# A change to a kernel

A Trainium2 kernel in Tile for eight cores. Each change is traced through the code before it is run; then its result is given, and at the end why.

## The inputs

From the reference program:

~~~python
kernel_name = 'mk_cond_seq_d2_seqx_r4_63f1ce'
~~~

The reference program's inputs, by name, type and shape, before any split over the cores:

~~~text
x: bfloat16 [64, 64, 256]
cond_256: bfloat16 [64, 64]
L0_cond_attn_gamma_w: bfloat16 [256, 64]
L0_cond_attn_beta_w: bfloat16 [256, 64]
L0_cond_W_q: bfloat16 [256, 256]
L0_cond_W_k: bfloat16 [256, 256]
L0_cond_W_v: bfloat16 [256, 256]
L0_cond_W_o: bfloat16 [256, 256]
L0_cond_attn_alpha_w: bfloat16 [256, 64]
L0_cond_ffn_gamma_w: bfloat16 [256, 64]
L0_cond_ffn_beta_w: bfloat16 [256, 64]
L0_cond_gate_w: bfloat16 [1024, 256]
L0_cond_hidden_w: bfloat16 [1024, 256]
L0_cond_out_w: bfloat16 [256, 1024]
L0_cond_out_b: bfloat16 [256]
L0_cond_ffn_alpha_w: bfloat16 [256, 64]
L1_cond_weight: bfloat16 [256]
L1_cond_bias: bfloat16 [256]
L1_cond_lin_w: bfloat16 [256, 64]
L1_cond_lin_b: bfloat16 [256]
~~~

## The kernel

This version passes the check below.

~~~python
import numpy as np
import ml_dtypes
import concourse.bass as bass
from concourse import mybir
from concourse.libnrt import PhysicalAddress, get_dma_mask_from_physical, logical_to_physical_core_id
BF = mybir.dt.bfloat16
F32 = mybir.dt.float32
ALU = mybir.AluOpType
ACTF = mybir.ActivationFunctionType
AX = mybir.AxisListType
ALL = ("core_a", "core_b", "hbm")
def input_shard_spec():
    return {"x": (ALL, None, None), "cond_256": (ALL, None)}
def kernel(tc, ins, outs):
    nc = tc.nc
    out = outs[0]
    pe, dve, act, pool, sp = nc.tensor, nc.vector, nc.scalar, nc.gpsimd, nc.sync
    id_d = nc.inline_tensor(np.eye(128, dtype=np.float32).astype(ml_dtypes.bfloat16), name="cident")
    msk = np.zeros((128, 2), np.float32)
    for p in range(128):
        msk[p, (p // 16) % 2] = 1.0
    msk_d = nc.inline_tensor(msk, name="cmsk")
    with (
        tc.sbuf_pool(name="w", bufs=1) as W,
        tc.sbuf_pool(name="act", bufs=1) as A,
        tc.sbuf_pool(name="tmp", bufs=2) as T,
        tc.psum_pool(name="pss", bufs=4) as PSS,
        tc.psum_pool(name="psm", bufs=2) as PA,
        tc.psum_pool(name="psf", bufs=2) as PB,
    ):
        PH = ((PA, "pa"), (PB, "pb"))
        def ptile(h, shape, dt_, name):
            return PH[h][0].tile(shape, dt_, tag=PH[h][1], name=name)
        x_sb = A.tile([128, 4, 256], BF, name="x_sb")
        xv = ins["x"][:, :, :].rearrange("b l d -> (b l) d").rearrange("(t p) d -> p t d", p=128)
        idt = W.tile([128, 128], BF, name="idt")
        ident = idt[:, :]
        cond2 = W.tile([8, 2, 64], BF, name="cond2")
        wc = W.tile([128, 2, 8, 64], BF, name="wc")
        mk = W.tile([128, 2], F32, name="mk")
        wnat = {}
        cnames = ["L0_cond_attn_gamma_w", "L0_cond_attn_beta_w", "L0_cond_attn_alpha_w", "L0_cond_ffn_gamma_w",
                  "L0_cond_ffn_beta_w", "L0_cond_ffn_alpha_w", "L1_cond_lin_w"]
        def ld_c(eng, i):
            eng.dma_start(out=wc[:, :, i, :], in_=ins[cnames[i]][:, :].rearrange("(c p) t -> p c t", p=128))
        def ld_w(eng, n, rows_, cols):
            wnat[n] = W.tile([128, rows_ // 128, cols], BF, name=n)
            eng.dma_start(out=wnat[n][:], in_=ins[n][:, :].rearrange("(c p) d -> p c d", p=128))
        act.dma_start(out=cond2[:], in_=ins["cond_256"][:, None, :].to_broadcast([8, 2, 64]))
        sp.dma_start(out=x_sb[:, 0:2, :], in_=xv[:, 0:2, :])
        act.dma_start(out=idt[:], in_=id_d[:, :])
        ld_c(sp, 0)
        ld_c(act, 1)
        ld_w(sp, "L0_cond_W_q", 256, 256)
        act.dma_start(out=mk[:], in_=msk_d[:, :])
        ld_w(act, "L0_cond_W_k", 256, 256)
        ld_w(sp, "L0_cond_W_v", 256, 256)
        sp.dma_start(out=x_sb[:, 2:4, :], in_=xv[:, 2:4, :])
        ld_c(act, 2)
        ld_w(sp, "L0_cond_W_o", 256, 256)
        ld_c(act, 3)
        ld_w(sp, "L0_cond_gate_w", 1024, 256)
        ld_c(act, 4)
        ld_w(act, "L0_cond_hidden_w", 1024, 256)
        ld_w(sp, "L0_cond_out_w", 256, 1024)
        ld_c(act, 5)
        ld_c(act, 6)
        rows = W.tile([1, 2, 256], BF, name="rows")
        wb = W.tile([128, 2, 256], BF, name="wb")
        pool.dma_start(out=rows[:, 0, :], in_=ins["L0_cond_out_b"][None, :])
        pool.dma_start(out=rows[:, 1, :], in_=ins["L1_cond_lin_b"][None, :])
        pool.dma_start(out=wb[:, 0, :], in_=ins["L1_cond_weight"][:].partition_broadcast(128))
        pool.dma_start(out=wb[:, 1, :], in_=ins["L1_cond_bias"][:].partition_broadcast(128))
        one1 = W.tile([1, 128], BF, name="one1")
        nhalf = W.tile([128, 4], F32, name="nhalf")
        pool.memset(nhalf[:], -0.5)
        epsc = W.tile([128, 2, 4], F32, name="epsc")
        pool.memset(epsc[:, 0, :], 1e-6)
        pool.memset(epsc[:, 1, :], 1e-5)
        pool.memset(one1[:], 1.0)
        vbd = A.tile([128, 8, 8, 34], BF, name="vbd")
        pool.memset(vbd[:], 0.0)
        pool.memset(vbd[0:64, :, :, 32:33], 1.0)
        pool.memset(vbd[64:128, :, :, 33:34], 1.0)
        def evac(o, i, e):
            if e == "d":
                dve.tensor_copy(out=o, in_=i)
            else:
                act.copy(out=o, in_=i)
        p = ptile(1, [128, 8], F32, "p_t")
        pe.matmul(p[:], lhsT=cond2[:].rearrange("p a b -> p (a b)"), rhs=idt[0:8, 0:8], start=True, stop=True)
        tT = W.tile([128, 512], BF, name="tT")
        dve.tensor_copy(out=tT[:].rearrange("p (b l) -> p b l", b=8), in_=p[:, :, None].to_broadcast([128, 8, 64]))
        wcT = W.tile([128, 4, 256], BF, name="wcT")
        def cond_pair(pr, e):
            p = ptile(1, [128, 256], BF, "p_wc")
            k = 128 if pr < 3 else 64
            for c in range(2):
                pe.transpose(p[0:k, c * 128:(c + 1) * 128],
                             wc[:, c, 2 * pr:2 * pr + k // 64, :].rearrange("p a b -> p (a b)"), ident)
            evac(wcT[0:k, pr, :], p[0:k, :], e)
        def cw(i):
            h = i % 2
            return wcT[h * 64:(h + 1) * 64, i // 2, :], tT[h * 64:(h + 1) * 64, :]
        nat = {}
        def make_nat(key, i, h, e):
            w_, t_ = cw(i)
            if h == 0:
                nat[key] = A.tile([128, 4, 256], BF, name="nat_" + key)
            p = ptile(1, [128, 2, 256], F32, "p_nat")
            for j in range(2):
                t = 2 * h + j
                pe.matmul(p[:, j, :], lhsT=t_[:, t * 128:(t + 1) * 128], rhs=w_, start=True, stop=True)
            evac(nat[key][:, 2 * h:2 * h + 2, :], p[:], e)
        def transpose_w(dst, src_blocks, engs):
            n = len(src_blocks)
            for k, s in enumerate(range(0, n, 8)):
                m = min(8, n - s)
                p = ptile(1, [128, 1024], BF, "p_wt")
                for j in range(m):
                    pe.transpose(p[:, j * 128:(j + 1) * 128], src_blocks[s + j], ident)
                evac(dst[:, s * 128:(s + m) * 128], p[:, :m * 128], engs[k % len(engs)])
        wT = {}
        def make_qkv(n, e):
            wT[n] = W.tile([128, 2, 256], BF, name=n + "T")
            transpose_w(wT[n][:].rearrange("p a b -> p (a b)"),
                        [wnat[n][:, oc, kc * 128:(kc + 1) * 128] for kc in range(2) for oc in range(2)], e)
        cond_pair(0, "d")
        make_nat("g1", 0, 0, "d")
        make_qkv("L0_cond_W_q", "a")
        make_qkv("L0_cond_W_k", "d")
        make_qkv("L0_cond_W_v", "a")
        make_nat("g1", 0, 1, "d")
        woT = W.tile([128, 2, 256], BF, name="woT")
        gT = W.tile([128, 2, 1024], BF, name="gT")
        uT = W.tile([128, 2, 1024], BF, name="uT")
        owT = W.tile([128, 8, 256], BF, name="owT")
        W2 = W.tile([128, 256], BF, name="W2")
        Cb = W.tile([128, 256], F32, name="Cb")
        B2 = A.tile([128, 4, 256], F32, name="B2")
        tar = A.tile([128, 4, 256], F32, name="tar")
        wop = W.tile([128, 2, 2, 4, 2, 16], BF, name="wop")
        def setup_wo():
            cond_pair(1, "a")
            for oc in range(2):
                for c in range(2):
                    pool.tensor_copy(out=wop[:, oc, :, :, c, :],
                                     in_=wnat["L0_cond_W_o"][:, oc, c * 128:(c + 1) * 128].rearrange("p (r h d) -> p h r d", r=4, h=2, d=16))
            make_nat("a1", 2, 0, "a")
            transpose_w(woT[:].rearrange("p a b -> p (a b)"),
                        [wop[:, oc, h2].rearrange("p r c d -> p (r c d)") for h2 in range(2) for oc in range(2)], "a")
            make_nat("a1", 2, 1, "a")
        def setup_gu():
            cond_pair(2, "d")
            make_nat("g2", 3, 0, "a")
            transpose_w(gT[:].rearrange("p a b -> p (a b)"),
                        [wnat["L0_cond_gate_w"][:, oc, kc * 128:(kc + 1) * 128] for kc in range(2) for oc in range(8)], "da")
            transpose_w(uT[:].rearrange("p a b -> p (a b)"),
                        [wnat["L0_cond_hidden_w"][:, oc, kc * 128:(kc + 1) * 128] for kc in range(2) for oc in range(8)], "da")
            make_nat("g2", 3, 1, "a")
        def setup_ow():
            transpose_w(owT[:].rearrange("p a b -> p (a b)"),
                        [wnat["L0_cond_out_w"][:, oc, kc * 128:(kc + 1) * 128] for kc in range(8) for oc in range(2)], "da")
            make_nat("a2", 5, 0, "a")
            make_nat("a2", 5, 1, "a")
        def setup_fin():
            cond_pair(3, "d")
            pool.tensor_tensor(out=W2[:], in0=wb[:, 0, :], in1=wb[:, 0, :], op=ALU.mult)
            pool.tensor_tensor(out=Cb[:], in0=wb[:, 0, :], in1=wb[:, 1, :], op=ALU.mult)
            pool.tensor_tensor(out=Cb[:], in0=Cb[:], in1=wb[:, 1, :], op=ALU.add)
            w_, t_ = cw(6)
            for h in range(2):
                p = ptile(1, [128, 2, 256], F32, "p_tar")
                for j in range(2):
                    pe.matmul(p[:, j, :], lhsT=one1[:], rhs=rows[:, 1, :], start=j == 0, stop=False, skip_group_check=True)
                for j in range(2):
                    t = 2 * h + j
                    pe.matmul(p[:, j, :], lhsT=t_[:, t * 128:(t + 1) * 128], rhs=w_, start=False, stop=True, skip_group_check=True)
                act.activation(out=tar[:, 2 * h:2 * h + 2, :], in_=p[:], func=ACTF.Tanh)
                for t in (2 * h, 2 * h + 1):
                    pool.tensor_tensor(out=tar[:, t, :], in0=tar[:, t, :], in1=wb[:, 0, :], op=ALU.mult)
                    pool.tensor_tensor(out=B2[:, t, :], in0=tar[:, t, :], in1=Cb[:], op=ALU.add)
        def rstd_of(ms, n, eps, key):
            r = T.tile([128, n], F32, tag="r" + key, name="r")
            me = T.tile([128, n], F32, tag="me" + key, name="me")
            pool.tensor_tensor(out=me[:], in0=ms, in1=epsc[:, eps, :n], op=ALU.add)
            pool.tensor_tensor(out=r[:], in0=me[:], in1=nhalf[:, :n], op=ALU.pow)
            return r
        def ada_norm(hf, src, tiles, gkey, bi, dst, key, e):
            n = len(tiles)
            ss = T.tile([128, n], F32, tag="ss" + key, name="ss")
            for j, t in enumerate(tiles):
                sq = T.tile([128, 256], BF, tag="sq" + key, name="sq")
                act.activation(out=sq[:], in_=src(t), func=ACTF.Square, scale=0.0625, accum_out=ss[:, j:j + 1])
            r = rstd_of(ss[:], n, 0, key)
            hn = T.tile([128, n, 256], BF, tag="hn" + key, name="hn")
            w_, t_ = cw(bi)
            p = ptile(hf, [128, 2, n * 128], F32, "p_hT")
            for c in range(2):
                pe.matmul(p[:, c, :], lhsT=w_[:, c * 128:(c + 1) * 128], rhs=t_[:, tiles[0] * 128:tiles[0] * 128 + n * 128],
                          start=c == 0, stop=False, skip_group_check=True)
            for j, t in enumerate(tiles):
                dve.scalar_tensor_tensor(out=hn[:, j, :], in0=src(t), scalar=r[:, j:j + 1], in1=nat[gkey][:, t, :],
                                         op0=ALU.mult, op1=ALU.mult)
                for c in range(2):
                    pe.matmul(p[:, c, j * 128:(j + 1) * 128], lhsT=hn[:, j, c * 128:(c + 1) * 128], rhs=ident,
                              start=False, stop=True, skip_group_check=True)
            evac(dst, p[:], e)
        h1T = A.tile([128, 2, 512], BF, name="h1T")
        h2T = A.tile([128, 2, 512], BF, name="h2T")
        t1 = A.tile([128, 4, 256], BF, name="t1")
        actT = A.tile([128, 8, 512], BF, name="actT")
        res = A.tile([128, 4, 256], BF, name="res")
        x1p = {}
        def attention(hf):
            tiles = [2 * hf, 2 * hf + 1]
            tok = slice(hf * 256, hf * 256 + 256)
            ada_norm(hf, lambda t: x_sb[:, t, :], tiles, "g1", 1, h1T[:, :, tok], "a", "a")
            yield
            qb = T.tile([128, 2, 4, 2, 64], BF, tag="qb", name="qb")
            kT = T.tile([128, 2, 4, 64], BF, tag="kT", name="kT")
            p = ptile(hf, [128, 2, 4, 64], F32, "p_q")
            for c in range(2):
                for kc in range(2):
                    pe.matmul(p[:, c], lhsT=wT["L0_cond_W_q"][:, kc, c * 128:(c + 1) * 128], rhs=h1T[:, kc, tok],
                              start=kc == 0, stop=kc == 1)
            dve.tensor_scalar(out=qb[:, :, :, 0, :], in0=p[:], scalar1=mk[:, 0:1], scalar2=None, op0=ALU.mult)
            act.activation(out=qb[:, :, :, 1, :], in_=p[:], func=ACTF.Copy, scale=mk[:, 1:2])
            p = ptile(hf, [128, 2, 4, 64], F32, "p_k")
            for c in range(2):
                for kc in range(2):
                    pe.matmul(p[:, c], lhsT=wT["L0_cond_W_k"][:, kc, c * 128:(c + 1) * 128], rhs=h1T[:, kc, tok],
                              start=kc == 0, stop=kc == 1)
            evac(kT[:], p[:], "a")
            yield
            S = [PSS.tile([128, 4, 2, 64], F32, tag="s", name="S") for r in range(4)]
            for b in range(4):
                for c in range(2):
                    for r in range(4):
                        ps_ = slice(32 * r, 32 * r + 32)
                        pe.matmul(S[r][:, b, c, :], lhsT=qb[ps_, c, b].rearrange("p a b -> p (a b)"), rhs=kT[ps_, c, b, :],
                                  start=True, stop=True, tile_position=(32 * r, 0), skip_group_check=True)
            negM = T.tile([128, 4, 4, 2], BF, tag="negM", name="negM")
            PT = T.tile([128, 4, 4, 128], BF, tag="PT", name="PT")
            for r in range(4):
                dve.tensor_reduce(out=negM[:, r], in_=S[r][:], axis=AX.X, op=ALU.max, negate=True)
            p = ptile(hf, [128, 4, 128], F32, "p_v")
            for j in range(4):
                b = hf * 4 + j
                for kc in range(2):
                    for c in range(2):
                        pe.matmul(p[c * 64:(c + 1) * 64, j, :], lhsT=h1T[:, kc, b * 64:(b + 1) * 64],
                                  rhs=wT["L0_cond_W_v"][:, kc, c * 128:(c + 1) * 128], start=kc == 0, stop=kc == 1,
                                  skip_group_check=True)
            for c in range(2):
                evac(vbd[c * 64:(c + 1) * 64, hf * 4:hf * 4 + 4, :, c * 16:(c + 1) * 16],
                     p[c * 64:(c + 1) * 64].rearrange("p b (h d) -> p b h d", d=16), "a")
            yield
            for r in range(4):
                ST = PSS.tile([128, 4, 128], F32, tag="s", name="ST")
                ps_ = slice(32 * r, 32 * r + 32)
                for b in range(4):
                    for c in range(2):
                        pe.matmul(ST[c * 64:(c + 1) * 64, b, :], lhsT=kT[ps_, c, b, :],
                                  rhs=qb[ps_, c, b].rearrange("p a b -> p (a b)"),
                                  start=b == 0, stop=False, tile_position=(32 * r, 64 * c), skip_group_check=True)
                for b in range(4):
                    for c in range(2):
                        pe.matmul(ST[c * 64:(c + 1) * 64, b, :], lhsT=negM[:, r, b, c:c + 1].to_broadcast([128, 64]),
                                  rhs=ident, start=False, stop=b == 3, tile_position=(0, 64 * c), skip_group_check=True)
                act.activation(out=PT[:, r], in_=ST[:], func=ACTF.Exp, scale=0.25)
            yield
            OT = T.tile([128, 2, 4, 64], BF, tag="OT", name="OT")
            pT = ptile(hf, [128, 4, 128], BF, "p_ot")
            for j in range(2):
                pO = ptile(hf, [128, 2, 4, 34], F32, "p_o")
                for bb in range(2):
                    b = 2 * j + bb
                    for r in range(4):
                        for h2 in range(2):
                            pe.matmul(pO[64 * h2:64 * h2 + 64, bb, r, :], lhsT=PT[:, r, b, h2 * 64:(h2 + 1) * 64],
                                      rhs=vbd[:, hf * 4 + b, 2 * r + h2, :], start=True, stop=True, skip_group_check=True)
                R = T.tile([128, 2, 4, 2], F32, tag="R", name="R")
                dve.reciprocal(out=R[:], in_=pO[:, :, :, 32:34])
                On = T.tile([128, 2, 4, 2, 16], BF, tag="On", name="On")
                for bb in range(2):
                    dve.tensor_tensor(out=On[:, bb], in0=pO[:, bb, :, 0:32].rearrange("p r (c d) -> p r c d", c=2),
                                      in1=R[:, bb, :, :, None].to_broadcast([128, 4, 2, 16]), op=ALU.mult)
                for bb in range(2):
                    pe.transpose(pT[:, 2 * j + bb, :], On[:, bb].rearrange("p r c d -> p (r c d)"), ident)
            evac(OT[:], pT[:].rearrange("p b (h q) -> p h b q", h=2), "a")
            yield
            p = ptile(hf, [128, 2, 256], F32, "p_wo")
            for j in range(2):
                for h2 in range(2):
                    pe.matmul(p[:, j, :], lhsT=OT[:, h2, 2 * j:2 * j + 2, :].rearrange("p a b -> p (a b)"), rhs=woT[:, h2, :],
                              start=h2 == 0, stop=h2 == 1)
            ts = slice(tiles[0], tiles[0] + 2)
            dve.tensor_tensor(out=t1[:, ts, :], in0=p[:], in1=nat["a1"][:, ts, :], op=ALU.mult)
            q = ptile(hf, [128, 2, 256], F32, "x1p")
            pe.matmul(q[:], lhsT=ident, rhs=x_sb[:, ts, :], start=True, stop=False)
            pe.matmul(q[:], lhsT=ident, rhs=t1[:, ts, :], start=False, stop=True)
            x1p[hf] = q
            yield
            ada_norm(hf, lambda t: x1p[hf][:, t - 2 * hf, :], tiles, "g2", 4, h2T[:, :, tok], "f", "a")
        def ffn(hf):
            tiles = [2 * hf, 2 * hf + 1]
            ts = slice(tiles[0], tiles[0] + 2)
            tok = slice(hf * 256, hf * 256 + 256)
            for hp in range(4):
                pg = PSS.tile([128, 2, 256], F32, tag="s", name="p_g")
                pu = PSS.tile([128, 2, 256], F32, tag="s", name="p_u")
                for j in range(2):
                    hc = 2 * hp + j
                    for kc in range(2):
                        pe.matmul(pg[:, j, :], lhsT=gT[:, kc, hc * 128:(hc + 1) * 128], rhs=h2T[:, kc, tok], start=kc == 0, stop=kc == 1)
                    for kc in range(2):
                        pe.matmul(pu[:, j, :], lhsT=uT[:, kc, hc * 128:(hc + 1) * 128], rhs=h2T[:, kc, tok], start=kc == 0, stop=kc == 1)
                sg = T.tile([128, 2, 256], BF, tag="sg", name="sg")
                act.activation(out=sg[:], in_=pg[:], func=ACTF.Silu)
                dve.tensor_tensor(out=actT[:, 2 * hp:2 * hp + 2, tok], in0=pu[:], in1=sg[:], op=ALU.mult)
            yield
            py = ptile(hf, [128, 2, 256], F32, "p_y")
            for j in range(2):
                pe.matmul(py[:, j, :], lhsT=one1[:], rhs=rows[:, 0, :], start=j == 0, stop=False, skip_group_check=True)
            for hc in range(8):
                for j, t in enumerate(tiles):
                    pe.matmul(py[:, j, :], lhsT=actT[:, hc, t * 128:(t + 1) * 128], rhs=owT[:, hc, :], start=False, stop=hc == 7,
                              skip_group_check=True)
            t2 = T.tile([128, 2, 256], BF, tag="t2", name="t2")
            dve.tensor_tensor(out=t2[:], in0=py[:], in1=nat["a2"][:, ts, :], op=ALU.mult)
            y = ptile(hf, [128, 2, 256], F32, "p_yy")
            pe.matmul(y[:], lhsT=ident, rhs=x_sb[:, ts, :], start=True, stop=False)
            pe.matmul(y[:], lhsT=ident, rhs=t1[:, ts, :], start=False, stop=False)
            pe.matmul(y[:], lhsT=ident, rhs=t2[:], start=False, stop=True)
            mv = T.tile([128, 2, 2], F32, tag="mv", name="mv")
            for j in range(2):
                st = T.tile([128, 6], F32, tag="st", name="st")
                dve.bn_stats(out=st[:], in_=y[:, j, :])
                dve.bn_aggr(out=mv[:, j, :], in_=st[:])
            r = rstd_of(mv[:, :, 1], 2, 1, "l")
            for j, t in enumerate(tiles):
                z = T.tile([128, 256], F32, tag="z", name="z")
                dve.scalar_tensor_tensor(out=z[:], in0=y[:, j, :], scalar=mv[:, j, 0:1], in1=W2[:], op0=ALU.subtract, op1=ALU.mult)
                dve.scalar_tensor_tensor(out=res[:, t, :], in0=z[:], scalar=r[:, j:j + 1], in1=B2[:, t, :], op0=ALU.mult, op1=ALU.add)
        def run(*gens):
            live = list(gens)
            while live:
                live = [g for g in live if next(g, StopIteration) is not StopIteration]
        a0, a1, f0, f1 = attention(0), attention(1), ffn(0), ffn(1)
        def step(g):
            next(g, None)
        step(a0)
        step(a1)
        step(a0)
        step(a1)
        step(a0)
        setup_wo()
        step(a0)
        step(a1)
        step(a0)
        setup_gu()
        step(a1)
        step(a0)
        setup_ow()
        step(a1)
        step(a0)
        step(a1)
        setup_fin()
        step(f0)
        step(a1)
        every = A.tile([128, 2, 8, 512], BF, name="every")
        of = out[:, :, :].rearrange("b l d -> (b l) d").rearrange("(r h t p) d -> h p r t d", r=8, h=2, p=128)
        with tc.collective(replica_groups=[list(range(8))], shared_outs=[every[:]], sems=2) as cc:
            def gather(h):
                rh = res[:, 2 * h:2 * h + 2, :].rearrange("p t d -> p (t d)")
                for arm in tc.SwitchCoreId([mybir.EngineType.Pool, mybir.EngineType.SP]):
                    r = arm.logical % 8
                    phys = [logical_to_physical_core_id(arm.logical - r + k, arm.node_id_4, trn_type="TRN2") for k in range(8)]
                    if r:
                        pa = PhysicalAddress.from_phys(phys[0], node_id=arm.node_id_4)
                        cc.remote_dma(every[:, h, r, :], rh, remote_sem=cc.sems[h], pid=pa.pnc, routing_id=pa.rid,
                                      dma_engine_mask=get_dma_mask_from_physical(phys[r], phys[0]))
                    else:
                        if h == 0:
                            cc.wait_entry_barrier(synchronizes=[every[:]])
                        inc = sum(bin(get_dma_mask_from_physical(phys[k], phys[0])).count("1") for k in range(1, 8))
                        cc.wait_inc(cc.sems[h], inc, acquire=[every[:, h, 1:8, :]])
                        sp.dma_start(out=of[h, :, 0], in_=res[:, 2 * h:2 * h + 2, :])
                        for r0, r1 in ((1, 8),):
                            for t in range(2):
                                sp.dma_start(out=of[h, :, r0:r1, t], in_=every[:, h, r0:r1, t * 256:(t + 1) * 256])
            step(f0)
            gather(0)
            run(f1)
            gather(1)
~~~

## The check

Each version is built for the chip and then run in the instruction-level simulator with its race detector on. The run must end, and the outputs must be finite and agree with the reference within bounds. A version can fail by a data race, a semaphore race, a deadlock, NaN or inf, wrong values, a read of memory that it has not written, or a refusal by the build. The simulator fills memory that was never written with NaN and refuses most reads of bytes that still belong to an earlier tile. Tile gives a tile its slot at its first write; tiles of one tag take their slots in the order in which the code first writes them, while other ready work may be reordered; a deadlock over slots is found when the kernel is built.

## Change 1, to the kernel above

~~~diff
--- before.py
+++ after.py
@@ -24,6 +24,7 @@
         tc.sbuf_pool(name="w", bufs=1) as W,
         tc.sbuf_pool(name="act", bufs=1) as A,
         tc.sbuf_pool(name="tmp", bufs=2) as T,
+        tc.tile_pool(name="dr", bufs=1, space=bass.MemoryType.DRAM) as DR,
         tc.psum_pool(name="pss", bufs=4) as PSS,
         tc.psum_pool(name="psm", bufs=2) as PA,
         tc.psum_pool(name="psf", bufs=2) as PB,
@@ -46,42 +47,47 @@
         def ld_w(eng, n, rows_, cols):
             wnat[n] = W.tile([128, rows_ // 128, cols], BF, name=n)
             eng.dma_start(out=wnat[n][:], in_=ins[n][:, :].rearrange("(c p) d -> p c d", p=128))
+        gT = W.tile([128, 2, 1024], BF, name="gT")
+        uT = W.tile([128, 2, 1024], BF, name="uT")
+        owT = W.tile([128, 8, 256], BF, name="owT")
+        rows = W.tile([1, 2, 256], BF, name="rows")
+        wb = W.tile([128, 256], BF, name="wb")
+        wb8 = W.tile([8, 2, 256], BF, name="wb8")
         act.dma_start(out=cond2[:], in_=ins["cond_256"][:, None, :].to_broadcast([8, 2, 64]))
+        ld_c(sp, 0)
+        act.dma_start(out=idt[:], in_=id_d[:, :])
         sp.dma_start(out=x_sb[:, 0:2, :], in_=xv[:, 0:2, :])
-        act.dma_start(out=idt[:], in_=id_d[:, :])
-        ld_c(sp, 0)
         ld_c(act, 1)
         ld_w(sp, "L0_cond_W_q", 256, 256)
-        act.dma_start(out=mk[:], in_=msk_d[:, :])
-        ld_w(act, "L0_cond_W_k", 256, 256)
+        pool.dma_start(out=mk[:], in_=msk_d[:, :])
+        ld_w(sp, "L0_cond_W_k", 256, 256)
         ld_w(sp, "L0_cond_W_v", 256, 256)
         sp.dma_start(out=x_sb[:, 2:4, :], in_=xv[:, 2:4, :])
-        ld_c(act, 2)
-        ld_w(sp, "L0_cond_W_o", 256, 256)
-        ld_c(act, 3)
-        ld_w(sp, "L0_cond_gate_w", 1024, 256)
-        ld_c(act, 4)
-        ld_w(act, "L0_cond_hidden_w", 1024, 256)
-        ld_w(sp, "L0_cond_out_w", 256, 1024)
-        ld_c(act, 5)
-        ld_c(act, 6)
-        rows = W.tile([1, 2, 256], BF, name="rows")
-        wb = W.tile([128, 2, 256], BF, name="wb")
+        ld_w(pool, "L0_cond_W_o", 256, 256)
+        ld_c(pool, 2)
+        ld_c(pool, 3)
+        ld_c(pool, 4)
+        ld_c(pool, 5)
+        ld_c(pool, 6)
+        sp.dma_start_transpose(out=gT[:], in_=ins["L0_cond_gate_w"][:, :])
+        sp.dma_start_transpose(out=uT[:], in_=ins["L0_cond_hidden_w"][:, :])
+        sp.dma_start_transpose(out=owT[:], in_=ins["L0_cond_out_w"][:, :])
         pool.dma_start(out=rows[:, 0, :], in_=ins["L0_cond_out_b"][None, :])
         pool.dma_start(out=rows[:, 1, :], in_=ins["L1_cond_lin_b"][None, :])
-        pool.dma_start(out=wb[:, 0, :], in_=ins["L1_cond_weight"][:].partition_broadcast(128))
-        pool.dma_start(out=wb[:, 1, :], in_=ins["L1_cond_bias"][:].partition_broadcast(128))
+        pool.dma_start(out=wb8[:, 0, :], in_=ins["L1_cond_weight"][:].partition_broadcast(8))
+        pool.dma_start(out=wb8[:, 1, :], in_=ins["L1_cond_bias"][:].partition_broadcast(8))
+        pool.dma_start(out=wb[:], in_=ins["L1_cond_weight"][:].partition_broadcast(128))
         one1 = W.tile([1, 128], BF, name="one1")
         nhalf = W.tile([128, 4], F32, name="nhalf")
-        pool.memset(nhalf[:], -0.5)
+        dve.memset(nhalf[:], -0.5)
         epsc = W.tile([128, 2, 4], F32, name="epsc")
-        pool.memset(epsc[:, 0, :], 1e-6)
-        pool.memset(epsc[:, 1, :], 1e-5)
-        pool.memset(one1[:], 1.0)
+        dve.memset(epsc[:, 0, :], 1e-6)
+        dve.memset(epsc[:, 1, :], 1e-5)
+        dve.memset(one1[:], 1.0)
         vbd = A.tile([128, 8, 8, 34], BF, name="vbd")
-        pool.memset(vbd[:], 0.0)
-        pool.memset(vbd[0:64, :, :, 32:33], 1.0)
-        pool.memset(vbd[64:128, :, :, 33:34], 1.0)
+        dve.memset(vbd[:], 0.0)
+        dve.memset(vbd[0:64, :, :, 32:33], 1.0)
+        dve.memset(vbd[64:128, :, :, 33:34], 1.0)
         def evac(o, i, e):
             if e == "d":
                 dve.tensor_copy(out=o, in_=i)
@@ -91,6 +97,8 @@
         pe.matmul(p[:], lhsT=cond2[:].rearrange("p a b -> p (a b)"), rhs=idt[0:8, 0:8], start=True, stop=True)
         tT = W.tile([128, 512], BF, name="tT")
         dve.tensor_copy(out=tT[:].rearrange("p (b l) -> p b l", b=8), in_=p[:, :, None].to_broadcast([128, 8, 64]))
+        t8 = W.tile([128, 8], BF, name="t8")
+        dve.tensor_copy(out=t8[:], in_=p[:])
         wcT = W.tile([128, 4, 256], BF, name="wcT")
         def cond_pair(pr, e):
             p = ptile(1, [128, 256], BF, "p_wc")
@@ -132,54 +140,49 @@
         make_qkv("L0_cond_W_v", "a")
         make_nat("g1", 0, 1, "d")
         woT = W.tile([128, 2, 256], BF, name="woT")
-        gT = W.tile([128, 2, 1024], BF, name="gT")
-        uT = W.tile([128, 2, 1024], BF, name="uT")
-        owT = W.tile([128, 8, 256], BF, name="owT")
         W2 = W.tile([128, 256], BF, name="W2")
-        Cb = W.tile([128, 256], F32, name="Cb")
-        B2 = A.tile([128, 4, 256], F32, name="B2")
-        tar = A.tile([128, 4, 256], F32, name="tar")
         wop = W.tile([128, 2, 2, 4, 2, 16], BF, name="wop")
+        crow = W.tile([8, 4, 256], BF, name="crow")
+        c8 = W.tile([8, 2, 256], F32, name="c8")
+        natb = A.tile([128, 4, 4, 256], BF, name="natb")
+        for i, key in enumerate(("a1", "g2", "a2", "B2")):
+            nat[key] = natb[:, :, i, :]
+        scr = DR.tile([8, 1024], BF, name="scr")
+        def setup_rows():
+            cond_pair(1, "a")
+            p = ptile(1, [8, 2, 256], F32, "p_r0")
+            for j, i in enumerate((2, 3)):
+                w_, _ = cw(i)
+                h = i % 2
+                pe.matmul(p[:, j, :], lhsT=t8[h * 64:(h + 1) * 64, :], rhs=w_, start=True, stop=True)
+            evac(crow[:, 0:2, :], p[:], "a")
+            cond_pair(2, "d")
+            cond_pair(3, "d")
+            p = ptile(1, [8, 2, 256], F32, "p_r1")
+            w_, _ = cw(5)
+            pe.matmul(p[:, 0, :], lhsT=t8[64:128, :], rhs=w_, start=True, stop=True)
+            w_, _ = cw(6)
+            pe.matmul(p[:, 1, :], lhsT=t8[0:64, :], rhs=w_, start=True, stop=False)
+            pe.matmul(p[:, 1, :], lhsT=one1[:, 0:8], rhs=rows[:, 1, :], start=False, stop=True)
+            evac(crow[:, 2, :], p[:, 0, :], "a")
+            act.activation(out=c8[:, 0, :], in_=p[:, 1, :], func=ACTF.Tanh)
+            pool.tensor_tensor(out=c8[:, 1, :], in0=wb8[:, 0, :], in1=wb8[:, 1, :], op=ALU.mult)
+            pool.tensor_tensor(out=c8[:, 1, :], in0=c8[:, 1, :], in1=wb8[:, 1, :], op=ALU.add)
+            pool.tensor_tensor(out=c8[:, 0, :], in0=c8[:, 0, :], in1=wb8[:, 0, :], op=ALU.mult)
+            pool.tensor_tensor(out=crow[:, 3, :], in0=c8[:, 0, :], in1=c8[:, 1, :], op=ALU.add)
+            sp.dma_start(out=scr[:], in_=crow[:].rearrange("p a b -> p (a b)"))
+            sv = scr[:].rearrange("(t h) f -> h t f", h=2)
+            for h in range(2):
+                sp.dma_start(out=natb[64 * h:64 * h + 64].rearrange("p t i d -> p t (i d)"),
+                             in_=sv[h:h + 1].to_broadcast([64, 4, 1024]))
+            pool.tensor_tensor(out=W2[:], in0=wb[:], in1=wb[:], op=ALU.mult)
         def setup_wo():
-            cond_pair(1, "a")
             for oc in range(2):
                 for c in range(2):
                     pool.tensor_copy(out=wop[:, oc, :, :, c, :],
                                      in_=wnat["L0_cond_W_o"][:, oc, c * 128:(c + 1) * 128].rearrange("p (r h d) -> p h r d", r=4, h=2, d=16))
-            make_nat("a1", 2, 0, "a")
             transpose_w(woT[:].rearrange("p a b -> p (a b)"),
                         [wop[:, oc, h2].rearrange("p r c d -> p (r c d)") for h2 in range(2) for oc in range(2)], "a")
-            make_nat("a1", 2, 1, "a")
-        def setup_gu():
-            cond_pair(2, "d")
-            make_nat("g2", 3, 0, "a")
-            transpose_w(gT[:].rearrange("p a b -> p (a b)"),
-                        [wnat["L0_cond_gate_w"][:, oc, kc * 128:(kc + 1) * 128] for kc in range(2) for oc in range(8)], "da")
-            transpose_w(uT[:].rearrange("p a b -> p (a b)"),
-                        [wnat["L0_cond_hidden_w"][:, oc, kc * 128:(kc + 1) * 128] for kc in range(2) for oc in range(8)], "da")
-            make_nat("g2", 3, 1, "a")
-        def setup_ow():
-            transpose_w(owT[:].rearrange("p a b -> p (a b)"),
-                        [wnat["L0_cond_out_w"][:, oc, kc * 128:(kc + 1) * 128] for kc in range(8) for oc in range(2)], "da")
-            make_nat("a2", 5, 0, "a")
-            make_nat("a2", 5, 1, "a")
-        def setup_fin():
-            cond_pair(3, "d")
-            pool.tensor_tensor(out=W2[:], in0=wb[:, 0, :], in1=wb[:, 0, :], op=ALU.mult)
-            pool.tensor_tensor(out=Cb[:], in0=wb[:, 0, :], in1=wb[:, 1, :], op=ALU.mult)
-            pool.tensor_tensor(out=Cb[:], in0=Cb[:], in1=wb[:, 1, :], op=ALU.add)
-            w_, t_ = cw(6)
-            for h in range(2):
-                p = ptile(1, [128, 2, 256], F32, "p_tar")
-                for j in range(2):
-                    pe.matmul(p[:, j, :], lhsT=one1[:], rhs=rows[:, 1, :], start=j == 0, stop=False, skip_group_check=True)
-                for j in range(2):
-                    t = 2 * h + j
-                    pe.matmul(p[:, j, :], lhsT=t_[:, t * 128:(t + 1) * 128], rhs=w_, start=False, stop=True, skip_group_check=True)
-                act.activation(out=tar[:, 2 * h:2 * h + 2, :], in_=p[:], func=ACTF.Tanh)
-                for t in (2 * h, 2 * h + 1):
-                    pool.tensor_tensor(out=tar[:, t, :], in0=tar[:, t, :], in1=wb[:, 0, :], op=ALU.mult)
-                    pool.tensor_tensor(out=B2[:, t, :], in0=tar[:, t, :], in1=Cb[:], op=ALU.add)
         def rstd_of(ms, n, eps, key):
             r = T.tile([128, n], F32, tag="r" + key, name="r")
             me = T.tile([128, n], F32, tag="me" + key, name="me")
@@ -211,7 +214,7 @@
         t1 = A.tile([128, 4, 256], BF, name="t1")
         actT = A.tile([128, 8, 512], BF, name="actT")
         res = A.tile([128, 4, 256], BF, name="res")
-        x1p = {}
+        x1 = A.tile([128, 4, 256], BF, name="x1")
         def attention(hf):
             tiles = [2 * hf, 2 * hf + 1]
             tok = slice(hf * 256, hf * 256 + 256)
@@ -297,12 +300,9 @@
                               start=h2 == 0, stop=h2 == 1)
             ts = slice(tiles[0], tiles[0] + 2)
             dve.tensor_tensor(out=t1[:, ts, :], in0=p[:], in1=nat["a1"][:, ts, :], op=ALU.mult)
-            q = ptile(hf, [128, 2, 256], F32, "x1p")
-            pe.matmul(q[:], lhsT=ident, rhs=x_sb[:, ts, :], start=True, stop=False)
-            pe.matmul(q[:], lhsT=ident, rhs=t1[:, ts, :], start=False, stop=True)
-            x1p[hf] = q
-            yield
-            ada_norm(hf, lambda t: x1p[hf][:, t - 2 * hf, :], tiles, "g2", 4, h2T[:, :, tok], "f", "a")
+            dve.tensor_tensor(out=x1[:, ts, :], in0=t1[:, ts, :], in1=x_sb[:, ts, :], op=ALU.add)
+            yield
+            ada_norm(hf, lambda t: x1[:, t, :], tiles, "g2", 4, h2T[:, :, tok], "f", "a")
         def ffn(hf):
             tiles = [2 * hf, 2 * hf + 1]
             ts = slice(tiles[0], tiles[0] + 2)
@@ -330,8 +330,7 @@
             t2 = T.tile([128, 2, 256], BF, tag="t2", name="t2")
             dve.tensor_tensor(out=t2[:], in0=py[:], in1=nat["a2"][:, ts, :], op=ALU.mult)
             y = ptile(hf, [128, 2, 256], F32, "p_yy")
-            pe.matmul(y[:], lhsT=ident, rhs=x_sb[:, ts, :], start=True, stop=False)
-            pe.matmul(y[:], lhsT=ident, rhs=t1[:, ts, :], start=False, stop=False)
+            pe.matmul(y[:], lhsT=ident, rhs=x1[:, ts, :], start=True, stop=False)
             pe.matmul(y[:], lhsT=ident, rhs=t2[:], start=False, stop=True)
             mv = T.tile([128, 2, 2], F32, tag="mv", name="mv")
             for j in range(2):
@@ -342,7 +341,7 @@
             for j, t in enumerate(tiles):
                 z = T.tile([128, 256], F32, tag="z", name="z")
                 dve.scalar_tensor_tensor(out=z[:], in0=y[:, j, :], scalar=mv[:, j, 0:1], in1=W2[:], op0=ALU.subtract, op1=ALU.mult)
-                dve.scalar_tensor_tensor(out=res[:, t, :], in0=z[:], scalar=r[:, j:j + 1], in1=B2[:, t, :], op0=ALU.mult, op1=ALU.add)
+                dve.scalar_tensor_tensor(out=res[:, t, :], in0=z[:], scalar=r[:, j:j + 1], in1=nat["B2"][:, t, :], op0=ALU.mult, op1=ALU.add)
         def run(*gens):
             live = list(gens)
             while live:
@@ -355,18 +354,16 @@
         step(a0)
         step(a1)
         step(a0)
+        setup_rows()
+        step(a0)
+        step(a1)
+        step(a0)
         setup_wo()
-        step(a0)
-        step(a1)
-        step(a0)
-        setup_gu()
-        step(a1)
-        step(a0)
-        setup_ow()
-        step(a1)
-        step(a0)
-        step(a1)
-        setup_fin()
+        step(a1)
+        step(a0)
+        step(a1)
+        step(a0)
+        step(a1)
         step(f0)
         step(a1)
         every = A.tile([128, 2, 8, 512], BF, name="every")
~~~

### Trace

1. The diff in order.
- DRAM pool `DR`, one buffer.
- Loads: `gT`, `uT`, `owT` become targets of `sp.dma_start_transpose`; `wb` becomes [128,256] and `wb8` [8,2,256] is new; several loads move to `pool`; the three natural FFN weights go.
- Memsets of `nhalf`, `epsc`, `one1`, `vbd` move from `pool` to `dve`.
- `t8` [128,8] is copied from `p_t`.
- `setup_gu`, `setup_ow`, `setup_fin`, `Cb`, `B2`, `tar` go. `setup_rows` adds `crow`, `c8`, `natb`, `scr` and PSUM tiles `p_r0`, `p_r1` (tag "pb").
- `x1` in SBUF replaces PSUM `x1p`; the `y` chain loses one matmul.
- `nat["B2"]` replaces `B2`; the step schedule is rearranged.

2. Transposed loads. The old block order gave `gT[p, kc, r] = W[r, kc*128+p]`, with W [1024,256]. A transpose of [1024,256] has 256 rows, split as two chunks of 128 onto [128,2,1024]. `owT` [128,8,256] from [256,1024] splits 1024 into eight chunks. The element counts agree: 262144 each. The Trainium skill's DMA page requires an SP or ACT queue, an SBUF destination and a 2-byte type. The old `sp` loads into BF tiles moved these weights without a cast, so the type is 2 bytes. All three transposes sit on `sp`, so there is one transposing stream. Remote sends come at the end, and Tile serializes them against transposes. How the builder maps a three-dimensional `out` is not printed; the natural chunk order fits.

3. Moved loads and memsets. `mk` is F32 to F32 from `msk_d`. The halves of `vbd`, `[0:64, ..., 32:33]` and `[64:128, ..., 33:34]`, are rewritten on one engine with tracked dependencies. `one1` is written before `lhsT=one1[:, 0:8]`. `wc` slots 2 to 6 are loaded before `cond_pair(1)`, `(2)` and `(3)`. Nothing lacks a writer.

4. `t8`. `p_t` holds cond transposed, duplicated on partitions 0-63 and 64-127 because `cond2` repeats it twice. `dve.tensor_copy(out=t8[:], in_=p[:])` is a second read of the same tile before the next "pb" tiles can take its slot. Values: `t8[h*64+k, b] = cond[b,k]`.

5. Rows and their meaning. Row 0 uses `cw(2)`, row 1 `cw(3)`, row 2 `cw(5)`, row 3 the tanh of `cw(6)` plus bias. The keys are `("a1","g2","a2","B2")`, which matches. The fourth row is tanh·w + (w·b + b), as before, now rounded to BF. The second `ada_norm` still uses `cw(4)`, at `wcT[0:64, 2]`, written by `cond_pair(2, "d")` in `setup_rows`, ahead of step 7 of `a0`.

6. DRAM trip. `scr` [8,1024] is viewed as "(t h) f -> h t f": batch 2t+h. For h=0, t=0 it is batch 0 on partitions 0-63; for h=1, t=3 it is batch 7 on partitions 64-127. Token 128t+64h+l belongs to batch 2t+h, so the map is right. Could the reads run before the write lands? Two DMAs on one queue are not ordered by the queue, but `scr` is a Tile tile, so the read-after-write is tracked and waits for completion.

7. Scheduling and slots. The steps of `a0` before `setup_rows` are 3; then step 4, `a1` step 3, `a0` step 5, `setup_wo`, `a1` step 4, and `a0` step 6 reads `woT` and `nat["a1"]`, both issued earlier. Tag "pb" with two slots takes `p_wc`, `p_r0`, `p_wc`, `p_wc`, `p_r1`; each is evacuated by an instruction that needs no later tile of that tag. The former long-lived `x1p` slot is gone. No slot cycle appears.

8. `x1`. `t1 + x_sb` is written in step 6, for `ts`, and read in step 7 and in `ffn`. The `y` chain is start on `x1`, stop on `t2`. The extra BF rounding is about one part in 512 before a layer norm whose result is BF anyway. No gross value error follows.

9. PSUM in `setup_rows`. `p_r0` is [8,2,256] F32, 2048 bytes per partition: exactly one bank, partitions 0-7, quadrant 0. The loop is `for j, i in enumerate((2, 3))`.
- j=0, i=2, h=0: `lhsT=t8[0:64, :]`, rhs `wcT[0:64, 1, :]`, columns 0-255. Row tile 0.
- j=1, i=3, h=1: `lhsT=t8[64:128, :]`, rhs `wcT[64:128, 1, :]`, columns 256-511. Row tile 64.
Is accumulation broken? No: each is start and stop, and the second start clears bits, not data.
Are the two writes ordered? They are adjacent on TensorE with no evacuation between, and their array rows are disjoint. The Trainium skill's PSUM page says different row tiles may not access one bank at the same time, that software must synchronize them, and that such writes into one bank × quadrant raise a collision at four or more columns; here there are 256. Tile gives two TensorE instructions queue order only, and its exception is exactly this case. Queue order does not keep tiles apart, since matmuls on distinct row groups run concurrently.

10. `p_r1` repeats the pattern: `t8[64:128, :]` into `p[:, 0, :]`, then `t8[0:64, :]` into `p[:, 1, :]`, followed by the K=1 bias matmul. The last two share row 0, so they do not add a disjoint pair, but the first two do.

11. Does the old code already contain such a pair? `make_nat` uses one `i`, and so one row tile, for both j. Attention gives each r its own `S[r]` and its own `ST`. In `ST` and in `ada_norm`, partial-row matmuls meet full 128-row ones, whose rows overlap. `setup_fin` used rows starting at 0 for both groups. So disjoint row tiles in one bank are new with this change.

12. Weighing. Layout, values, DRAM ordering, slots and the schedule close. What remains is the pair of unsynchronized row-tile writes into one bank in `p_r0`, met before the same pair in `p_r1`. Whether the simulator's detector models concurrency between row tiles is not printed, which leaves a sizeable chance of a pass. The forecast is a PSUM bank conflict first at `p_r0`.

Verdict before the run: it fails with a data race (chance of passing: 43 in 100).

### Result

The version failed with a data race.

~~~text
concourse.bass_interp.WorkerRaceCondition: Worker process crashed during simulation: 1 (exit code 1), 2 (exit code 1), 3 (exit code 1), 4 (exit code 1), 5 (exit code 1), 6 (exit code 1), 7 (exit code 1), 8 (exit code 1)
Worker 1 raised bass_rust.PsumBankConflict: PSUM bank conflict (core 0): PE WRITE(p_r0_353) and the earlier PE WRITE(p_r0_353) both use PSUM bank 6, partitions 0-31, and nothing orders them: the earlier instruction is PE instruction #250 and engine PE is only synchronized with PE instructions through #194. PSUM collision: two Tensor Engine matmuls from different row tiles (stationary operands at SBUF partitions 0 and 64, tiling mode 64x32) write the same PSUM bank quadrant (partitions 0-7 and 0-7) without ordering. The PE array runs different row tiles of one tiling mode concurrently; on trn2  [cut]
Prior Instruction I-354 :  PE Matmult wait:S[Activation_88]>=15 out=[dt.float32@p_r0_353_set:[[512, 8], [1, 256]]] in=[dt.bfloat16@wcT_170_set+256:[[1024, 64], [1, 256]], dt.bfloat16@t8_168_set:[[8, 64], [1, 8]]] start_tensor_calc=True stop_tensor_calc=True tile_size=(64, 32) tile_position=(0, 0) ldweights=False  layer=timed_kernel
Current Instruction I-355 :  PE Matmult out=[dt.float32@p_r0_353_set+256:[[512, 8], [1, 256]]] in=[dt.bfloat16@wcT_170_set+65792:[[1024, 64], [1, 256]], dt.bfloat16@t8_168_set+512:[[8, 64], [1, 8]]] start_tensor_calc=True stop_tensor_calc=True tile_size=(64, 32) tile_position=(64, 0) ldweights=False  update:S[PE_88]+=13 layer=timed_kernel
Prior Instruction Traceback:
File "kernel.py", line 357, in kernel
setup_rows()
File "kernel.py", line 157, in setup_rows
pe.matmul(p[:, j, :], lhsT=t8[h * 64:(h + 1) * 64, :], rhs=w_, start=True, stop=True)
~~~

## Trying a fix

Steps 9 and 10 found it. I-354 (`tile_position=(0, 0)`) and I-355 (`(64, 0)`) write `p_r0_353`, bank 6, unordered; the text after "on trn2" is cut. Each row tile needs its own PSUM tile. `p_r1` mixes rows 64 and 0 likewise.

~~~diff
--- before.py
+++ after.py
@@ -151,20 +151,21 @@
         def setup_rows():
             cond_pair(1, "a")
-            p = ptile(1, [8, 2, 256], F32, "p_r0")
             for j, i in enumerate((2, 3)):
                 w_, _ = cw(i)
                 h = i % 2
-                pe.matmul(p[:, j, :], lhsT=t8[h * 64:(h + 1) * 64, :], rhs=w_, start=True, stop=True)
-            evac(crow[:, 0:2, :], p[:], "a")
+                p = ptile(1, [8, 256], F32, "p_r0")
+                pe.matmul(p[:], lhsT=t8[h * 64:(h + 1) * 64, :], rhs=w_, start=True, stop=True)
+                evac(crow[:, j, :], p[:], "a")
             cond_pair(2, "d")
             cond_pair(3, "d")
-            p = ptile(1, [8, 2, 256], F32, "p_r1")
+            p = ptile(1, [8, 256], F32, "p_r1")
             w_, _ = cw(5)
-            pe.matmul(p[:, 0, :], lhsT=t8[64:128, :], rhs=w_, start=True, stop=True)
+            pe.matmul(p[:], lhsT=t8[64:128, :], rhs=w_, start=True, stop=True)
+            evac(crow[:, 2, :], p[:], "a")
+            p = ptile(1, [8, 256], F32, "p_r2")
             w_, _ = cw(6)
-            pe.matmul(p[:, 1, :], lhsT=t8[0:64, :], rhs=w_, start=True, stop=False)
-            pe.matmul(p[:, 1, :], lhsT=one1[:, 0:8], rhs=rows[:, 1, :], start=False, stop=True)
-            evac(crow[:, 2, :], p[:, 0, :], "a")
-            act.activation(out=c8[:, 0, :], in_=p[:, 1, :], func=ACTF.Tanh)
+            pe.matmul(p[:], lhsT=t8[0:64, :], rhs=w_, start=True, stop=False)
+            pe.matmul(p[:], lhsT=one1[:, 0:8], rhs=rows[:, 1, :], start=False, stop=True)
+            act.activation(out=c8[:, 0, :], in_=p[:], func=ACTF.Tanh)
             pool.tensor_tensor(out=c8[:, 1, :], in0=wb8[:, 0, :], in1=wb8[:, 1, :], op=ALU.mult)
             pool.tensor_tensor(out=c8[:, 1, :], in0=c8[:, 1, :], in1=wb8[:, 1, :], op=ALU.add)
~~~

Each row tile now has its own "pb" tile, and two live tiles never share a bank. A reused slot waits for the ScalarE read of its old tile. Two more tiles pass through the two slots, each read before a later one is needed, so no slot cycle appears. The K=1 bias matmul still meets the row-0 group, as in the old `setup_fin`. The transposed loads and the `scr` trip remain unproven, since the crash came before their results were compared. Chance of passing: 86 in 100.

The patched version passed the check.

The run confirms the race is gone, and the transposed loads and the `scr` trip gave values within bounds; the patched version was not run on a chip. The patch cures the fault and gives up only the joint evacuation of `crow[:, 0:2, :]`. The `p_r1` hunk was not tested alone. "A reused slot waits for the ScalarE read" is not true of every slot: `cond_pair(2, "d")` and `cond_pair(3, "d")` evacuate on VectorE.

## Why change 1 failed

The Trainium skill's PSUM page decides the case: different row tiles may not write one bank at the same time, and software must order them. Tile leaves such a pair to queue order, and disjoint columns do not help. Before the change `make_nat` used one index `i`, and so one row tile, for each PSUM tile, so indices 2, 3 and 5 never mixed row tiles in a bank. A chip is harmed: that page measures error 1004 at four or more columns.

The trace in hindsight. Steps 9 and 10 reached the cause; 9 decided it, with the bank size, row tiles 0 and 64 and 256 columns all right. The result settles step 12's doubt whether the detector models row tiles.

Step 10's "The last two share row 0" is right: the bias operand `one1[:, 0:8]` has K=1 from partition 0, and the patched version keeps that pair in one tile and passes.

Step 11 holds: `cw(i)` gives `make_nat` one row tile for both j, and in `ST` and in `ada_norm` the partial-row matmuls share a bank only with others of their own row tile and with full 128-row ones.

One detail of step 2 is false: "The old `sp` loads into BF tiles moved these weights" does not fit `L0_cond_hidden_w`, which the old code loaded with `ld_w(act, ...)`. A DMA from that queue cannot cast either, so the 2-byte type still follows.

Step 2 leaned on the unprinted builder mapping of `out`; the pass of the patched version bears it out.

To carry over. When small-K matmuls are packed into one PSUM tile, list the start partition of each stationary operand: matmuls from disjoint row tiles of one tiling mode may not write one bank and quadrant at the same time, even where their columns are disjoint. In one tiling mode and one bank quadrant they need a real order between them, which queue order is not, or separate PSUM tiles, which is the plain way in Tile.
